# A change to a kernel

A Trainium2 kernel in Tile for eight cores. Each change is traced through the code before it is run; then its result is given, and at the end why.

## The inputs

From the reference program:

~~~python
kernel_name = 'mk_rec_standalone_d1_rec_r8_745814'
_drawn_inputs = setup_float32
def setup_float32(seed: int=0):
    np.random.seed(seed)
    _w = jnp.asarray
    def _rec_inputs():
        import jax
        import jax.numpy as jnp
        _rk = jax.random.key(0)
        r_x0 = -0.000292821 + 1.00034 * jax.random.normal(jax.random.fold_in(_rk, 1), (512, 32, 64), jnp.float32)
        return r_x0
    r_x0 = _rec_inputs()
    def _L0_rec_setup():
        import jax, jax.numpy as jnp
        import numpy as np
        B, M, D = (256, 32, 64)
        SIZES = (128, 128, 128)
        def _cin(x0, Ws, bs):
            h = x0
            outs = []
            n = len(Ws)
            for i in range(n):
                H = h.shape[1]
                Wk = Ws[i].reshape(Ws[i].shape[0], H, M)
                xk = jax.nn.relu(jnp.einsum('bhd,bmd,ohm->bod', h, x0, Wk) + bs[i][None, :, None])
                if i != n - 1:
                    half = xk.shape[1] // 2
                    outs.append(xk[:, :half])
                    h = xk[:, half:]
                else:
                    outs.append(xk)
            return jnp.concatenate([o.sum(axis=-1) for o in outs], axis=1)
        key = jax.random.key(0)
        ks = jax.random.split(key, 7)
        x0 = jax.random.normal(ks[0], (B, M, D), dtype=jnp.float32)
        inp = {'x0': x0}
        prev = M
        for i, s in enumerate(SIZES):
            inp[f'W{i + 1}'] = jax.random.normal(ks[1 + 2 * i], (s, prev * M), dtype=jnp.float32) * 0.05
            inp[f'b{i + 1}'] = jnp.zeros((s,), dtype=jnp.float32)
            prev = s // 2 if i != len(SIZES) - 1 else s
        return inp
    _L0_rec_all = _L0_rec_setup()
    _L0_rec_in = {k: v for k, v in _L0_rec_all.items() if k in ('W1', 'b1', 'W2', 'b2', 'W3', 'b3')}
    del _L0_rec_all
    return {'r_x0': r_x0, 'L0_rec_W1': _L0_rec_in['W1'], 'L0_rec_b1': _L0_rec_in['b1'], 'L0_rec_W2': _L0_rec_in['W2'], 'L0_rec_b2': _L0_rec_in['b2'], 'L0_rec_W3': _L0_rec_in['W3'], 'L0_rec_b3': _L0_rec_in['b3']}
def setup_float32(seed=0):
    import zlib
    import numpy as np
    out = dict(_drawn_inputs(seed))
    spreads = {'L0_rec_b1': (0.0, 0.34), 'L0_rec_b2': (0.0, 0.398), 'L0_rec_b3': (0.0, 0.358)}
    factors = {}
    for name, (base, spread) in spreads.items():
        noise = np.random.default_rng([zlib.crc32(name.encode()), seed]).standard_normal(out[name].shape)
        drawn = base * np.exp(spread * noise) if base else spread * noise
        out[name] = jnp.asarray(drawn.astype(out[name].dtype))
    for name, factor in factors.items():
        out[name] = (out[name] * factor).astype(out[name].dtype)
    return out
def setup_inputs():
    return {k: jnp.asarray(v).astype(jnp.bfloat16) for k, v in setup_float32(0).items()}
~~~

## The kernel

This version passes the check below.

~~~python
import concourse.bass as bass
from concourse import mybir
from concourse.masks import make_identity
BF = mybir.dt.bfloat16
F32 = mybir.dt.float32
ALU = mybir.AluOpType
ACT = mybir.ActivationFunctionType
AX = mybir.AxisListType
NCH = 8
CW = 512
def input_shard_spec():
    return {"r_x0": (("core_a", "core_b", "hbm"), None, None)}
def view(t, off, dims):
    base = t[:]
    return bass.AP(base.tensor, base.offset + off, [list(base.ap[0])] + [list(d) for d in dims])
def kernel(tc, ins, outs):
    nc = tc.nc
    with (
        tc.sbuf_pool(name="const", bufs=1) as cp,
        tc.sbuf_pool(name="bp", bufs=4) as bp,
        tc.sbuf_pool(name="b1p", bufs=3) as b1p,
        tc.sbuf_pool(name="zp", bufs=9) as zp,
        tc.sbuf_pool(name="zgp", bufs=10) as zgp,
        tc.sbuf_pool(name="ap", bufs=3) as ap_,
        tc.psum_pool(name="ps1", bufs=4) as ps1,
        tc.psum_pool(name="ps2", bufs=1) as ps2,
        tc.psum_pool(name="ps3", bufs=1) as ps3,
        tc.psum_pool(name="psb", bufs=2) as psb,
        tc.tile_pool(name="dram", bufs=1, space=bass.MemoryType.DRAM) as dp,
        tc.manual_schedule(),
        nc.allow_low_precision(reason="bf16 operands; sums are fp32 inside, stored at output precision"),
    ):
        body(tc, nc, ins, outs, cp, bp, b1p, zp, zgp, ap_, ps1, ps2, ps3, psb, dp)
def body(tc, nc, ins, outs, cp, bp, b1p, zp, zgp, ap_, ps1, ps2, ps3, psb, dp):
    x, out = ins["r_x0"], outs[0]
    W1, W2, W3 = ins["L0_rec_W1"], ins["L0_rec_W2"], ins["L0_rec_W3"]
    xt = x[:, :, :].rearrange("b m d -> m b d")
    xm = dp.tile([48, 4096], BF, name="xm")
    A1 = cp.tile([128, 4096], BF, name="A1")
    xs0 = cp.tile([32, CW], BF, name="xs0")
    xr0 = cp.tile([128, 2, CW], BF, name="xr0")
    xr1 = cp.tile([128, 2, CW], BF, name="xr1")
    zr = cp.tile([128, 2, CW], BF, name="zr")
    w1 = cp.tile([128, 48, 32], BF, name="w1")
    w2 = cp.tile([128, 4096], BF, name="w2")
    w3 = cp.tile([128, 4096], BF, name="w3")
    braw = cp.tile([128, 3], BF, name="braw")
    bias = cp.tile([128, 3], F32, name="bias")
    ident = cp.tile([128, 128], BF, name="ident")
    id2 = cp.tile([128, 64], BF, name="id2")
    E = cp.tile([128, 4, 128], BF, name="E")
    S = cp.tile([32, 4, 128], BF, name="S")
    I4 = cp.tile([32, 128], BF, name="I4")
    xs = cp.tile([32, CW], BF, name="xs")
    wd = cp.tile([128, 32, 48], BF, name="wd")
    V = cp.tile([128, 20, 32], BF, name="V")
    w1T = cp.tile([128, 5, 128], BF, name="w1T")
    wT = [cp.tile([128, 16, 128], BF, name=f"wT{i}") for i in range(2)]
    acc12 = cp.tile([128, 64], BF, name="acc12")
    acc3 = cp.tile([128, 64], F32, name="acc3")
    acc3b = cp.tile([128, 64], BF, name="acc3b")
    xmf = xm[:, :]
    def bd(v, d=64):
        return v.rearrange("m (b d) -> m b d", d=64)
    def xrows(row, dims, lo, n):
        return bass.AP(xmf.tensor, xmf.offset + row * 4096 + lo, [list(d) for d in dims] + [[1, n]])
    xc0 = xt[:, 0:8]
    nc.scalar.dma_start(out=w1[:, 0:32, :], in_=W1[:, :])
    nc.sync.dma_start(out=bd(xs[:]), in_=xc0)
    nc.sync.dma_start(out=bd(xm[0:32, 0:1024]), in_=xt[:, 0:16])
    nc.scalar.dma_start(out=bd(xs0[0:16, :]), in_=xc0[16:32])
    nc.sync.dma_start(out=bd(xm[32:48, 0:1024]), in_=xt[0:16, 0:16])
    nc.scalar.dma_start(out=bd(xs0[16:32, :]), in_=xc0[0:16])
    nc.sync.dma_start(out=w2[:, 2032:4080], in_=W2[:, :])
    nc.scalar.preload_act_table(ACT.Relu)
    warm = cp.tile([128, CW], BF, name="warm")
    nc.vector.memset(warm[:], 0.0)
    nc.gpsimd.memset(ident[:], 0.0)
    make_identity(nc, ident[:], nomemset=True)
    for i, n in enumerate(("L0_rec_b1", "L0_rec_b2", "L0_rec_b3")):
        nc.gpsimd.dma_start(out=braw[:, i : i + 1], in_=ins[n][:].unsqueeze(1))
    pw = ps2.tile([128, CW], F32, name="p2")
    for _ in range(6):
        nc.tensor.matmul(pw[:], warm[:, 0:128], warm[:], start=True, stop=True)
    nc.vector.tensor_reduce(
        out=id2[:, 0:32], in_=ident[:].rearrange("p (r c) -> p c r", r=4), axis=AX.X, op=ALU.add
    )
    nc.vector.tensor_copy(out=id2[:, 32:64], in_=id2[:, 0:32])
    idb = id2[0:32, :]
    nc.vector.tensor_copy(
        out=S[:].rearrange("p t (g i) -> p t g i", g=4),
        in_=bass.AP(idb.tensor, idb.offset, [list(idb.ap[0]), [4, 4], [1, 4], [1, 32]]),
    )
    nc.vector.tensor_copy(
        out=I4[:].rearrange("p (g i) -> p g i", g=4),
        in_=id2[0:32, 0:32].unsqueeze(1).broadcast_to([32, 4, 32]),
    )
    for r in range(2):
        rs = slice(32 * r, 32 * r + 32)
        src = ident[rs, :]
        src = bass.AP(src.tensor, src.offset + 36 * r, [list(src.ap[0]), [1, 4], [16, 2], [0, 64]])
        dst = E[rs].rearrange("p k (j h) -> p k j h", j=2)
        nc.gpsimd.tensor_copy(out=dst, in_=src)
    A2 = [None] * NCH
    A3 = [None] * NCH
    S12 = [None] * NCH
    B = [None] * NCH
    B1 = [None] * NCH
    P1 = [None] * NCH
    Z1 = [None] * NCH
    pa = psb.tile([128, CW], F32, name="pb")
    nc.tensor.matmul(pa[:], I4[:], xs[:], start=True, stop=True, tile_position=(0, 0))
    pb1 = [ps1.tile([128, CW], F32, name="p1") for _ in range(4)]
    for t in range(4):
        nc.tensor.matmul(pb1[t][:], S[:, t], xs[:], start=True, stop=True, tile_position=(0, 0))
    z = zp.tile([128, 4, CW], BF, name="z")
    b1 = b1p.tile([128, 4, CW], BF, name="b1")
    nc.scalar.copy(out=A1[:, 0:CW], in_=pa[:])
    for t in (2, 3):
        nc.scalar.copy(out=b1[:, t], in_=pb1[t][:])
    nc.gpsimd.tensor_tensor(out=z[:, 3], in0=A1[:, 0:CW], in1=b1[:, 3], op=ALU.mult)
    Z1[0] = z
    nc.vector.tensor_copy(out=w1[:, 32:48, :], in_=w1[:, 0:16, :])
    nc.vector.tensor_copy(out=wd[:, :, 0:32], in_=w1[:, 0:32, :])
    nc.vector.tensor_copy(out=wd[:, :, 32:48], in_=w1[:, 0:32, 0:16])
    nc.vector.tensor_tensor(
        out=V[:, 1:16, :], in0=view(wd, 1, [[1, 15], [49, 32]]), in1=view(w1, 32, [[32, 15], [33, 32]]), op=ALU.add
    )
    nc.vector.tensor_copy(out=V[:, 0, :], in_=view(wd, 0, [[49, 32]]))
    nc.vector.tensor_copy(out=V[:, 16:20, :], in_=view(wd, 16, [[0, 4], [49, 32]]))
    for t in (0, 1):
        nc.vector.tensor_tensor(out=z[:, t], in0=A1[:, 0:CW], in1=pb1[t][:], op=ALU.mult)
    nc.vector.tensor_tensor(out=z[:, 2], in0=A1[:, 0:CW], in1=b1[:, 2], op=ALU.mult)
    nc.vector.tensor_tensor(out=zr[0:32, 0], in0=xs[:], in1=xs0[:], op=ALU.mult)
    pt = psb.tile([128, 1024], BF, name="pb")
    for t in range(5):
        nc.tensor.transpose(
            pt[:, 128 * t : 128 * t + 128], V[:, 4 * t : 4 * t + 4, :].rearrange("p s i -> p (s i)"), ident[:]
        )
    nc.scalar.copy(out=w1T[:], in_=pt[:, 0:640].rearrange("p (t o) -> p t o", o=128))
    def load_l1(c):
        lo = c * CW
        nc.sync.dma_start(out=A1[:, lo : lo + CW], in_=xrows(0, [[0, 4], [4096, 32]], lo, CW))
        b1 = b1p.tile([128, 4, CW], BF, name="b1")
        for t in range(4):
            nc.sync.dma_start(out=b1[:, t], in_=xrows(4 * t, [[4096, 4], [4096, 32]], lo, CW))
        B1[c] = b1
    def load_b(c, hfs=(0, 1)):
        lo = c * CW
        if B[c] is None:
            B[c] = bp.tile([128, 16, CW], BF, name="b")
        for hf in hfs:
            for j in range(2):
                nc.sync.dma_start(
                    out=B[c][64 * j : 64 * j + 64, 8 * hf : 8 * hf + 8],
                    in_=xrows(16 * j + 8 * hf, [[0, 64], [4096, 8]], lo, CW),
                )
    def load_xr(q):
        for xr, row in ((xr0, 0), (xr1, 16)):
            nc.sync.dma_start(out=xr[:, q], in_=xrows(row, [[CW, 4], [4096, 32]], 4 * q * CW, CW))
    def sel_b(c, ks):
        if B[c] is None:
            B[c] = bp.tile([128, 16, CW], BF, name="b")
        for k in ks:
            r, kk = divmod(k, 4)
            rs = slice(32 * r, 32 * r + 32)
            p = psb.tile([128, CW], F32, name="pb")
            nc.tensor.matmul(
                p[:], E[rs, kk], A1[rs, c * CW : (c + 1) * CW], start=True, stop=True, tile_position=(32 * r, 0)
            )
            nc.scalar.copy(out=B[c][:, k], in_=p[:])
    def rem_mm(c):
        g, q = c % 4, c // 4
        P1[c] = ps1.tile([128, CW], F32, name="p1")
        rs = slice(32 * g, 32 * g + 32)
        nc.tensor.matmul(P1[c][:], w1T[rs, 4], zr[rs, q], start=True, stop=False, tile_position=(32 * g, 0))
    def rem(q, cs):
        nc.vector.tensor_tensor(out=zr[:, q], in0=xr0[:, q], in1=xr1[:, q], op=ALU.mult)
        for c in cs:
            rem_mm(c)
    def z1(c):
        lo = c * CW
        z = zp.tile([128, 4, CW], BF, name="z")
        nc.vector.tensor_tensor(
            out=z[:], in0=A1[:, lo : lo + CW].unsqueeze(1).broadcast_to([128, 4, CW]), in1=B1[c][:], op=ALU.mult
        )
        Z1[c] = z
    def l1(c):
        p = P1[c]
        for t in range(4):
            nc.tensor.matmul(p[:], w1T[:, t], Z1[c][:, t], start=False, stop=t == 3)
        a2 = ap_.tile([128, CW], BF, name="a2")
        s12 = ap_.tile([128, CW], BF, name="s12")
        nc.scalar.activation(a2[0:64], p[64:128], ACT.Relu, bias=bias[64:128, 0:1])
        nc.scalar.activation(a2[64:128], p[64:128], ACT.Relu, bias=bias[64:128, 0:1])
        nc.scalar.activation(s12[0:64], p[0:64], ACT.Relu, bias=bias[0:64, 0:1])
        A2[c], S12[c] = a2, s12
    def prods(c, a, npool, order=tuple(range(0, 16, 4))):
        nd = 16 - npool
        zs = []
        for k in range(nd, 16):
            zg = zgp.tile([128, CW], BF, name="zg")
            nc.gpsimd.tensor_tensor(out=zg[:], in0=a[:], in1=B[c][:, k], op=ALU.mult)
            zs.append((k, zg[:]))
        zd = []
        k = 0
        while k < nd:
            n = min(4, nd - k)
            z = zp.tile([128, 4, CW], BF, name="z")
            nc.vector.tensor_tensor(
                out=z[:, 0:n], in0=a[:].unsqueeze(1).broadcast_to([128, n, CW]), in1=B[c][:, k : k + n], op=ALU.mult
            )
            zd += [(k + i, z[:, i]) for i in range(n)]
            k += n
        return zd + zs
    Z2 = [None] * NCH
    Z3 = [None] * NCH
    def l2(c):
        p = ps2.tile([128, CW], F32, name="p2")
        for i, (k, zz) in enumerate(Z2[c]):
            nc.tensor.matmul(p[:], wT[0][:, k], zz, start=i == 0, stop=i == 15)
        a3 = ap_.tile([128, CW], BF, name="a3")
        nc.scalar.activation(a3[0:64], p[64:128], ACT.Relu, bias=bias[64:128, 1:2])
        nc.scalar.activation(a3[64:128], p[64:128], ACT.Relu, bias=bias[64:128, 1:2])
        nc.scalar.activation(S12[c][64:128], p[0:64], ACT.Relu, bias=bias[0:64, 1:2])
        A3[c] = a3
    def l3(c):
        p = ps3.tile([128, CW], F32, name="p3")
        for i, (k, zz) in enumerate(Z3[c]):
            nc.tensor.matmul(p[:], wT[1][:, k], zz, start=i == 0, stop=i == 15)
        r = ap_.tile([128, CW], BF, name="r3")
        for b in range(8):
            nc.scalar.activation(
                r[:, 64 * b : 64 * b + 64], p[:, 64 * b : 64 * b + 64], ACT.Relu,
                bias=bias[:, 2:3], accum_out=acc3[:, 8 * c + b : 8 * c + b + 1],
            )
    def red(c):
        nc.vector.tensor_reduce(
            out=acc12[:, 8 * c : 8 * c + 8], in_=S12[c][:].rearrange("p (b d) -> p b d", d=64), axis=AX.X, op=ALU.add
        )
    def wprep(i, dve):
        w, T = (w2, w3)[i], wT[i]
        if dve:
            nc.vector.tensor_copy(out=w[:, 0:2032], in_=w[:, 2032:4064])
        else:
            nc.gpsimd.tensor_copy(out=w[:, 0:2032], in_=w[:, 2032:4064])
        for hf in range(2):
            pt = psb.tile([128, 1024], BF, name="pb")
            for kk in range(8):
                k = 8 * hf + kk
                nc.tensor.transpose(pt[:, 128 * kk : 128 * kk + 128], w[:, k : k + 32 * 127 + 1 : 32], ident[:])
            dst, src = T[:, 8 * hf : 8 * hf + 8], pt[:].rearrange("p (t o) -> p t o", o=128)
            if dve:
                nc.vector.tensor_copy(out=dst, in_=src)
            else:
                nc.scalar.copy(out=dst, in_=src)
    nc.vector.tensor_copy(out=bias[:], in_=braw[:])
    load_b(0, (1,))
    load_l1(1)
    nc.sync.dma_start(out=bd(xm[0:32, 1024:4096]), in_=xt[:, 16:64])
    nc.sync.dma_start(out=bd(xm[32:48, 1024:4096]), in_=xt[0:16, 16:64])
    load_b(1, (1,))
    load_xr(0)
    nc.sync.dma_start(out=w3[:, 2032:4080], in_=W3[:, :])
    load_l1(2)
    load_b(2)
    sel_b(0, range(0, 3))
    rem_mm(0)
    l1(0)
    wprep(0, True)
    sel_b(0, range(3, 8))
    Z2[0] = prods(0, A2[0], 4)
    z1(1)
    rem(0, (1, 2, 3))
    l1(1)
    sel_b(1, range(0, 8))
    load_l1(3)
    load_xr(1)
    z1(2)
    wprep(1, False)
    every = [cp.tile([48, 8, 256], BF, name="every0"), cp.tile([16, 8, 256], BF, name="every1")]
    fins = [cp.tile([48, 256], BF, name="fin0"), cp.tile([16, 256], BF, name="fin1")]
    def finish(i, lo, n):
        nc.vector.tensor_copy(out=acc3b[:, lo : lo + n], in_=acc3[:, lo : lo + n])
        pf = psb.tile([128, 1024], BF, name="pb")
        nc.tensor.transpose(pf[0:n, 0:128], acc12[:, lo : lo + n], ident[:])
        nc.tensor.transpose(pf[0:n, 128:256], acc3b[:, lo : lo + n], ident[:])
        nc.vector.tensor_copy(out=fins[i][:], in_=pf[0:n, 0:256])
    def send(cc, i):
        inc = cc.remote_dma_broadcast_einops(
            every[i][:], fins[i][:], remote_sem=cc.sems[i], repeat="R p f -> S p R f"
        )
        cc.wait_inc(cc.sems[i], inc, acquire=[every[i][:]])
    def store(i, lo, n):
        nc.sync.dma_start(out=out[:, :].rearrange("(r p) f -> p r f", r=8)[lo : lo + n], in_=every[i][:])
    def period(p):
        if p >= 1:
            Z3[p - 1] = prods(p - 1, A3[p - 1], 3)
        if p < NCH:
            l2(p)
        if p + 3 < NCH:
            z1(p + 3)
        if p + 1 < NCH:
            Z2[p + 1] = prods(p + 1, A2[p + 1], 4)
        if p >= 1:
            red(p - 1)
        if p + 3 < NCH:
            load_b(p + 3)
        if p + 4 < NCH:
            load_l1(p + 4)
        if p + 2 < NCH:
            if p + 2 == 4:
                rem(1, (4, 5, 6, 7))
            l1(p + 2)
        if p >= 1:
            l3(p - 1)
    for p in range(NCH - 1):
        period(p)
    with tc.collective(replica_groups=[list(range(8))], shared_outs=[every[0][:], every[1][:]], sems=2) as cc:
        finish(0, 0, 48)
        send(cc, 0)
        store(0, 0, 48)
        period(NCH - 1)
        Z3[7] = prods(7, A3[7], 3)
        red(7)
        l3(7)
        finish(1, 48, 16)
        send(cc, 1)
        store(1, 48, 16)
~~~

## The check

Each version is built for the chip and then run in the instruction-level simulator with its race detector on. The run must end, and the outputs must be finite and agree with the reference within bounds. A version can fail by a data race, a semaphore race, a deadlock, NaN or inf, wrong values, a read of memory that it has not written, or a refusal by the build. The simulator fills memory that was never written with NaN and refuses most reads of bytes that still belong to an earlier tile. Tile gives a tile its slot at its first write; tiles of one tag take their slots in the order in which the code first writes them, while other ready work may be reordered; a deadlock over slots is found when the kernel is built.

## Change 1, to the kernel above

~~~diff
--- before.py
+++ after.py
@@ -23,23 +23,22 @@
         tc.sbuf_pool(name="zgp", bufs=10) as zgp,
         tc.sbuf_pool(name="ap", bufs=3) as ap_,
         tc.psum_pool(name="ps1", bufs=4) as ps1,
-        tc.psum_pool(name="ps2", bufs=1) as ps2,
-        tc.psum_pool(name="ps3", bufs=1) as ps3,
-        tc.psum_pool(name="psb", bufs=2) as psb,
+        tc.psum_pool(name="psb", bufs=4) as psb,
         tc.tile_pool(name="dram", bufs=1, space=bass.MemoryType.DRAM) as dp,
         tc.manual_schedule(),
         nc.allow_low_precision(reason="bf16 operands; sums are fp32 inside, stored at output precision"),
     ):
-        body(tc, nc, ins, outs, cp, bp, b1p, zp, zgp, ap_, ps1, ps2, ps3, psb, dp)
-def body(tc, nc, ins, outs, cp, bp, b1p, zp, zgp, ap_, ps1, ps2, ps3, psb, dp):
+        body(tc, nc, ins, outs, cp, bp, b1p, zp, zgp, ap_, ps1, psb, dp)
+def body(tc, nc, ins, outs, cp, bp, b1p, zp, zgp, ap_, ps1, psb, dp):
     x, out = ins["r_x0"], outs[0]
     W1, W2, W3 = ins["L0_rec_W1"], ins["L0_rec_W2"], ins["L0_rec_W3"]
     xt = x[:, :, :].rearrange("b m d -> m b d")
     xm = dp.tile([48, 4096], BF, name="xm")
     A1 = cp.tile([128, 4096], BF, name="A1")
-    xs0 = cp.tile([32, CW], BF, name="xs0")
+    xr01 = cp.tile([32, 2, CW], BF, name="xr01")
     xr0 = cp.tile([128, 2, CW], BF, name="xr0")
     xr1 = cp.tile([128, 2, CW], BF, name="xr1")
+    zr01 = cp.tile([32, 2, CW], BF, name="zr01")
     zr = cp.tile([128, 2, CW], BF, name="zr")
     w1 = cp.tile([128, 48, 32], BF, name="w1")
     w2 = cp.tile([128, 4096], BF, name="w2")
@@ -48,10 +47,11 @@
     bias = cp.tile([128, 3], F32, name="bias")
     ident = cp.tile([128, 128], BF, name="ident")
     id2 = cp.tile([128, 64], BF, name="id2")
-    E = cp.tile([128, 4, 128], BF, name="E")
-    S = cp.tile([32, 4, 128], BF, name="S")
-    I4 = cp.tile([32, 128], BF, name="I4")
-    xs = cp.tile([32, CW], BF, name="xs")
+    E = cp.tile([128, 8, 128], BF, name="E")
+    S = cp.tile([128, 4, 128], BF, name="S")
+    I4 = cp.tile([128, 128], BF, name="I4")
+    xs = cp.tile([128, CW], BF, name="xs")
+    warm = cp.tile([128, CW], BF, name="warm")
     wd = cp.tile([128, 32, 48], BF, name="wd")
     V = cp.tile([128, 20, 32], BF, name="V")
     w1T = cp.tile([128, 5, 128], BF, name="w1T")
@@ -64,43 +64,6 @@
         return v.rearrange("m (b d) -> m b d", d=64)
     def xrows(row, dims, lo, n):
         return bass.AP(xmf.tensor, xmf.offset + row * 4096 + lo, [list(d) for d in dims] + [[1, n]])
-    xc0 = xt[:, 0:8]
-    nc.scalar.dma_start(out=w1[:, 0:32, :], in_=W1[:, :])
-    nc.sync.dma_start(out=bd(xs[:]), in_=xc0)
-    nc.sync.dma_start(out=bd(xm[0:32, 0:1024]), in_=xt[:, 0:16])
-    nc.scalar.dma_start(out=bd(xs0[0:16, :]), in_=xc0[16:32])
-    nc.sync.dma_start(out=bd(xm[32:48, 0:1024]), in_=xt[0:16, 0:16])
-    nc.scalar.dma_start(out=bd(xs0[16:32, :]), in_=xc0[0:16])
-    nc.sync.dma_start(out=w2[:, 2032:4080], in_=W2[:, :])
-    nc.scalar.preload_act_table(ACT.Relu)
-    warm = cp.tile([128, CW], BF, name="warm")
-    nc.vector.memset(warm[:], 0.0)
-    nc.gpsimd.memset(ident[:], 0.0)
-    make_identity(nc, ident[:], nomemset=True)
-    for i, n in enumerate(("L0_rec_b1", "L0_rec_b2", "L0_rec_b3")):
-        nc.gpsimd.dma_start(out=braw[:, i : i + 1], in_=ins[n][:].unsqueeze(1))
-    pw = ps2.tile([128, CW], F32, name="p2")
-    for _ in range(6):
-        nc.tensor.matmul(pw[:], warm[:, 0:128], warm[:], start=True, stop=True)
-    nc.vector.tensor_reduce(
-        out=id2[:, 0:32], in_=ident[:].rearrange("p (r c) -> p c r", r=4), axis=AX.X, op=ALU.add
-    )
-    nc.vector.tensor_copy(out=id2[:, 32:64], in_=id2[:, 0:32])
-    idb = id2[0:32, :]
-    nc.vector.tensor_copy(
-        out=S[:].rearrange("p t (g i) -> p t g i", g=4),
-        in_=bass.AP(idb.tensor, idb.offset, [list(idb.ap[0]), [4, 4], [1, 4], [1, 32]]),
-    )
-    nc.vector.tensor_copy(
-        out=I4[:].rearrange("p (g i) -> p g i", g=4),
-        in_=id2[0:32, 0:32].unsqueeze(1).broadcast_to([32, 4, 32]),
-    )
-    for r in range(2):
-        rs = slice(32 * r, 32 * r + 32)
-        src = ident[rs, :]
-        src = bass.AP(src.tensor, src.offset + 36 * r, [list(src.ap[0]), [1, 4], [16, 2], [0, 64]])
-        dst = E[rs].rearrange("p k (j h) -> p k j h", j=2)
-        nc.gpsimd.tensor_copy(out=dst, in_=src)
     A2 = [None] * NCH
     A3 = [None] * NCH
     S12 = [None] * NCH
@@ -108,36 +71,12 @@
     B1 = [None] * NCH
     P1 = [None] * NCH
     Z1 = [None] * NCH
-    pa = psb.tile([128, CW], F32, name="pb")
-    nc.tensor.matmul(pa[:], I4[:], xs[:], start=True, stop=True, tile_position=(0, 0))
-    pb1 = [ps1.tile([128, CW], F32, name="p1") for _ in range(4)]
-    for t in range(4):
-        nc.tensor.matmul(pb1[t][:], S[:, t], xs[:], start=True, stop=True, tile_position=(0, 0))
-    z = zp.tile([128, 4, CW], BF, name="z")
-    b1 = b1p.tile([128, 4, CW], BF, name="b1")
-    nc.scalar.copy(out=A1[:, 0:CW], in_=pa[:])
-    for t in (2, 3):
-        nc.scalar.copy(out=b1[:, t], in_=pb1[t][:])
-    nc.gpsimd.tensor_tensor(out=z[:, 3], in0=A1[:, 0:CW], in1=b1[:, 3], op=ALU.mult)
-    Z1[0] = z
-    nc.vector.tensor_copy(out=w1[:, 32:48, :], in_=w1[:, 0:16, :])
-    nc.vector.tensor_copy(out=wd[:, :, 0:32], in_=w1[:, 0:32, :])
-    nc.vector.tensor_copy(out=wd[:, :, 32:48], in_=w1[:, 0:32, 0:16])
-    nc.vector.tensor_tensor(
-        out=V[:, 1:16, :], in0=view(wd, 1, [[1, 15], [49, 32]]), in1=view(w1, 32, [[32, 15], [33, 32]]), op=ALU.add
-    )
-    nc.vector.tensor_copy(out=V[:, 0, :], in_=view(wd, 0, [[49, 32]]))
-    nc.vector.tensor_copy(out=V[:, 16:20, :], in_=view(wd, 16, [[0, 4], [49, 32]]))
-    for t in (0, 1):
-        nc.vector.tensor_tensor(out=z[:, t], in0=A1[:, 0:CW], in1=pb1[t][:], op=ALU.mult)
-    nc.vector.tensor_tensor(out=z[:, 2], in0=A1[:, 0:CW], in1=b1[:, 2], op=ALU.mult)
-    nc.vector.tensor_tensor(out=zr[0:32, 0], in0=xs[:], in1=xs0[:], op=ALU.mult)
-    pt = psb.tile([128, 1024], BF, name="pb")
-    for t in range(5):
-        nc.tensor.transpose(
-            pt[:, 128 * t : 128 * t + 128], V[:, 4 * t : 4 * t + 4, :].rearrange("p s i -> p (s i)"), ident[:]
-        )
-    nc.scalar.copy(out=w1T[:], in_=pt[:, 0:640].rearrange("p (t o) -> p t o", o=128))
+    Z2 = [None] * NCH
+    Z3 = [None] * NCH
+    def stage_x(lo, hi):
+        b = slice(lo // 64, hi // 64)
+        nc.sync.dma_start(out=bd(xm[0:32, lo:hi]), in_=xt[:, b])
+        nc.sync.dma_start(out=bd(xm[32:48, lo:hi]), in_=xt[0:16, b])
     def load_l1(c):
         lo = c * CW
         nc.sync.dma_start(out=A1[:, lo : lo + CW], in_=xrows(0, [[0, 4], [4096, 32]], lo, CW))
@@ -155,29 +94,28 @@
                     out=B[c][64 * j : 64 * j + 64, 8 * hf : 8 * hf + 8],
                     in_=xrows(16 * j + 8 * hf, [[0, 64], [4096, 8]], lo, CW),
                 )
-    def load_xr(q):
-        for xr, row in ((xr0, 0), (xr1, 16)):
-            nc.sync.dma_start(out=xr[:, q], in_=xrows(row, [[CW, 4], [4096, 32]], 4 * q * CW, CW))
     def sel_b(c, ks):
-        if B[c] is None:
-            B[c] = bp.tile([128, 16, CW], BF, name="b")
         for k in ks:
-            r, kk = divmod(k, 4)
-            rs = slice(32 * r, 32 * r + 32)
             p = psb.tile([128, CW], F32, name="pb")
-            nc.tensor.matmul(
-                p[:], E[rs, kk], A1[rs, c * CW : (c + 1) * CW], start=True, stop=True, tile_position=(32 * r, 0)
-            )
+            nc.tensor.matmul(p[:], E[:, k], A1[:, c * CW : (c + 1) * CW], start=True, stop=True)
             nc.scalar.copy(out=B[c][:, k], in_=p[:])
-    def rem_mm(c):
-        g, q = c % 4, c // 4
+    def rem_mm(c, g, zz):
         P1[c] = ps1.tile([128, CW], F32, name="p1")
         rs = slice(32 * g, 32 * g + 32)
-        nc.tensor.matmul(P1[c][:], w1T[rs, 4], zr[rs, q], start=True, stop=False, tile_position=(32 * g, 0))
-    def rem(q, cs):
-        nc.vector.tensor_tensor(out=zr[:, q], in0=xr0[:, q], in1=xr1[:, q], op=ALU.mult)
-        for c in cs:
-            rem_mm(c)
+        nc.tensor.matmul(P1[c][:], w1T[rs, 4], zz, start=True, stop=False, tile_position=(32 * g, 0))
+    def rem01(c):
+        nc.vector.tensor_tensor(
+            out=zr01[:, c], in0=A1[0:32, c * CW : (c + 1) * CW], in1=xr01[:, c], op=ALU.mult
+        )
+    def load_xr(q, c, n):
+        for xr, row in ((xr0, 0), (xr1, 16)):
+            nc.sync.dma_start(out=xr[0 : 32 * n, q], in_=xrows(row, [[CW, n], [4096, 32]], c * CW, CW))
+    def rem(q, c, n):
+        nc.vector.tensor_tensor(
+            out=zr[0 : 32 * n, q], in0=xr0[0 : 32 * n, q], in1=xr1[0 : 32 * n, q], op=ALU.mult
+        )
+        for g in range(n):
+            rem_mm(c + g, g, zr[32 * g : 32 * g + 32, q])
     def z1(c):
         lo = c * CW
         z = zp.tile([128, 4, CW], BF, name="z")
@@ -190,44 +128,48 @@
         for t in range(4):
             nc.tensor.matmul(p[:], w1T[:, t], Z1[c][:, t], start=False, stop=t == 3)
         a2 = ap_.tile([128, CW], BF, name="a2")
-        s12 = ap_.tile([128, CW], BF, name="s12")
         nc.scalar.activation(a2[0:64], p[64:128], ACT.Relu, bias=bias[64:128, 0:1])
         nc.scalar.activation(a2[64:128], p[64:128], ACT.Relu, bias=bias[64:128, 0:1])
-        nc.scalar.activation(s12[0:64], p[0:64], ACT.Relu, bias=bias[0:64, 0:1])
-        A2[c], S12[c] = a2, s12
-    def prods(c, a, npool, order=tuple(range(0, 16, 4))):
+        A2[c] = a2
+    def s1(c):
+        s12 = ap_.tile([128, CW], BF, name="s12")
+        nc.scalar.activation(s12[0:64], P1[c][0:64], ACT.Relu, bias=bias[0:64, 0:1])
+        S12[c] = s12
+    def prod_v(c, a, ks):
+        n, k = len(ks), ks[0]
+        z = zp.tile([128, 4, CW], BF, name="z")
+        nc.vector.tensor_tensor(
+            out=z[:, 0:n], in0=a[:].unsqueeze(1).broadcast_to([128, n, CW]), in1=B[c][:, k : k + n], op=ALU.mult
+        )
+        return [(k + i, z[:, i]) for i in range(n)]
+    def prod_g(c, a, k):
+        zg = zgp.tile([128, CW], BF, name="zg")
+        nc.gpsimd.tensor_tensor(out=zg[:], in0=a[:], in1=B[c][:, k], op=ALU.mult)
+        return [(k, zg[:])]
+    def prods(c, a, npool):
         nd = 16 - npool
-        zs = []
+        zs, zd = [], []
         for k in range(nd, 16):
-            zg = zgp.tile([128, CW], BF, name="zg")
-            nc.gpsimd.tensor_tensor(out=zg[:], in0=a[:], in1=B[c][:, k], op=ALU.mult)
-            zs.append((k, zg[:]))
-        zd = []
-        k = 0
-        while k < nd:
-            n = min(4, nd - k)
-            z = zp.tile([128, 4, CW], BF, name="z")
-            nc.vector.tensor_tensor(
-                out=z[:, 0:n], in0=a[:].unsqueeze(1).broadcast_to([128, n, CW]), in1=B[c][:, k : k + n], op=ALU.mult
-            )
-            zd += [(k + i, z[:, i]) for i in range(n)]
-            k += n
+            zs += prod_g(c, a, k)
+        for k in range(0, nd, 4):
+            zd += prod_v(c, a, range(k, min(k + 4, nd)))
         return zd + zs
-    Z2 = [None] * NCH
-    Z3 = [None] * NCH
-    def l2(c):
-        p = ps2.tile([128, CW], F32, name="p2")
-        for i, (k, zz) in enumerate(Z2[c]):
-            nc.tensor.matmul(p[:], wT[0][:, k], zz, start=i == 0, stop=i == 15)
+    def macs(p, w, zz, between):
+        for i, (k, z) in enumerate(zz):
+            nc.tensor.matmul(p[:], wT[w][:, k], z, start=i == 0, stop=i == 15)
+            if i in between:
+                between[i]()
+    def l2(c, between={}):
+        p = psb.tile([128, CW], F32, name="pb")
+        macs(p, 0, Z2[c], between)
         a3 = ap_.tile([128, CW], BF, name="a3")
         nc.scalar.activation(a3[0:64], p[64:128], ACT.Relu, bias=bias[64:128, 1:2])
         nc.scalar.activation(a3[64:128], p[64:128], ACT.Relu, bias=bias[64:128, 1:2])
         nc.scalar.activation(S12[c][64:128], p[0:64], ACT.Relu, bias=bias[0:64, 1:2])
         A3[c] = a3
-    def l3(c):
-        p = ps3.tile([128, CW], F32, name="p3")
-        for i, (k, zz) in enumerate(Z3[c]):
-            nc.tensor.matmul(p[:], wT[1][:, k], zz, start=i == 0, stop=i == 15)
+    def l3(c, between={}):
+        p = psb.tile([128, CW], F32, name="pb")
+        macs(p, 1, Z3[c], between)
         r = ap_.tile([128, CW], BF, name="r3")
         for b in range(8):
             nc.scalar.activation(
@@ -238,46 +180,124 @@
         nc.vector.tensor_reduce(
             out=acc12[:, 8 * c : 8 * c + 8], in_=S12[c][:].rearrange("p (b d) -> p b d", d=64), axis=AX.X, op=ALU.add
         )
-    def wprep(i, dve):
-        w, T = (w2, w3)[i], wT[i]
-        if dve:
-            nc.vector.tensor_copy(out=w[:, 0:2032], in_=w[:, 2032:4064])
-        else:
-            nc.gpsimd.tensor_copy(out=w[:, 0:2032], in_=w[:, 2032:4064])
-        for hf in range(2):
-            pt = psb.tile([128, 1024], BF, name="pb")
-            for kk in range(8):
-                k = 8 * hf + kk
-                nc.tensor.transpose(pt[:, 128 * kk : 128 * kk + 128], w[:, k : k + 32 * 127 + 1 : 32], ident[:])
-            dst, src = T[:, 8 * hf : 8 * hf + 8], pt[:].rearrange("p (t o) -> p t o", o=128)
-            if dve:
-                nc.vector.tensor_copy(out=dst, in_=src)
-            else:
-                nc.scalar.copy(out=dst, in_=src)
-    nc.vector.tensor_copy(out=bias[:], in_=braw[:])
+    def wtrans(i, hf):
+        w = (w2, w3)[i]
+        pt = psb.tile([128, 1024], BF, name="pb")
+        for kk in range(8):
+            k = 8 * hf + kk
+            nc.tensor.transpose(pt[:, 128 * kk : 128 * kk + 128], w[:, k : k + 32 * 127 + 1 : 32], ident[:])
+        return pt
+    def wcopy(i, hf, pt, eng):
+        eng(out=wT[i][:, 8 * hf : 8 * hf + 8], in_=pt[:].rearrange("p (t o) -> p t o", o=128))
+    nc.scalar.dma_start(out=w1[:, 0:32, :], in_=W1[:, :])
+    nc.sync.dma_start(out=bd(xs[0:32, :]), in_=xt[:, 0:8])
+    stage_x(0, 1024)
+    nc.scalar.preload_act_table(ACT.Relu)
+    nc.sync.dma_start(out=w2[:, 2032:4080], in_=W2[:, :])
+    nc.sync.dma_start(out=xr01[:].rearrange("p c n -> p (c n)"), in_=xrows(16, [[4096, 32]], 0, 1024))
+    load_l1(1)
     load_b(0, (1,))
-    load_l1(1)
-    nc.sync.dma_start(out=bd(xm[0:32, 1024:4096]), in_=xt[:, 16:64])
-    nc.sync.dma_start(out=bd(xm[32:48, 1024:4096]), in_=xt[0:16, 16:64])
+    stage_x(1024, 2048)
     load_b(1, (1,))
-    load_xr(0)
     nc.sync.dma_start(out=w3[:, 2032:4080], in_=W3[:, :])
     load_l1(2)
-    load_b(2)
+    load_xr(0, 2, 2)
+    load_b(2, (1,))
+    load_l1(3)
+    stage_x(2048, 4096)
+    nc.vector.memset(warm[:], 0.0)
+    nc.gpsimd.memset(ident[:], 0.0)
+    make_identity(nc, ident[:], nomemset=True)
+    nc.vector.memset(xs[32:64, :], 0.0)
+    nc.vector.memset(xs[64:128, :], 0.0)
+    nc.vector.memset(S[:], 0.0)
+    nc.vector.memset(I4[:], 0.0)
+    for i, n in enumerate(("L0_rec_b1", "L0_rec_b2", "L0_rec_b3")):
+        nc.gpsimd.dma_start(out=braw[:, i : i + 1], in_=ins[n][:].unsqueeze(1))
+    pw = psb.tile([128, CW], F32, name="pb")
+    for _ in range(6):
+        nc.tensor.matmul(pw[:], warm[:, 0:128], warm[:], start=True, stop=True)
+    nc.vector.tensor_reduce(
+        out=id2[:, 0:32], in_=ident[:].rearrange("p (r c) -> p c r", r=4), axis=AX.X, op=ALU.add
+    )
+    nc.vector.tensor_copy(out=id2[:, 32:64], in_=id2[:, 0:32])
+    idb = id2[0:32, :]
+    nc.vector.tensor_copy(
+        out=I4[0:32].rearrange("p (g i) -> p g i", g=4),
+        in_=id2[0:32, 0:32].unsqueeze(1).broadcast_to([32, 4, 32]),
+    )
+    nc.vector.tensor_copy(
+        out=S[0:32].rearrange("p t (g i) -> p t g i", g=4),
+        in_=bass.AP(idb.tensor, idb.offset, [list(idb.ap[0]), [4, 4], [1, 4], [1, 32]]),
+    )
+    nc.gpsimd.memset(E[:], 0.0)
+    src = ident[0:32, :]
+    src = bass.AP(src.tensor, src.offset, [list(src.ap[0]), [1, 8], [16, 2], [0, 64]])
+    nc.gpsimd.tensor_copy(out=E[0:32].rearrange("p k (j h) -> p k j h", j=2), in_=src)
+    pa = psb.tile([128, CW], F32, name="pb")
+    nc.tensor.matmul(pa[:], I4[:], xs[:], start=True, stop=True)
+    pb1 = [ps1.tile([128, CW], F32, name="p1") for _ in range(4)]
+    for t in range(4):
+        nc.tensor.matmul(pb1[t][:], S[:, t], xs[:], start=True, stop=True)
+    z = zp.tile([128, 4, CW], BF, name="z")
+    b1 = cp.tile([128, 2, CW], BF, name="b10")
+    nc.scalar.copy(out=A1[:, 0:CW], in_=pa[:])
+    for t in (2, 3):
+        nc.scalar.copy(out=b1[:, t - 2], in_=pb1[t][:])
+    Z1[0] = z
+    nc.vector.tensor_copy(out=w1[:, 32:48, :], in_=w1[:, 0:16, :])
+    nc.vector.tensor_copy(out=wd[:, :, 0:32], in_=w1[:, 0:32, :])
+    nc.vector.tensor_copy(out=wd[:, :, 32:48], in_=w1[:, 0:32, 0:16])
+    nc.vector.tensor_tensor(
+        out=V[:, 1:16, :], in0=view(wd, 1, [[1, 15], [49, 32]]), in1=view(w1, 32, [[32, 15], [33, 32]]), op=ALU.add
+    )
+    nc.vector.tensor_copy(out=V[:, 0, :], in_=view(wd, 0, [[49, 32]]))
+    nc.vector.tensor_copy(out=V[:, 16:20, :], in_=view(wd, 16, [[0, 4], [49, 32]]))
+    for t in (0, 1):
+        nc.vector.tensor_tensor(out=z[:, t], in0=A1[:, 0:CW], in1=pb1[t][:], op=ALU.mult)
+    nc.vector.tensor_tensor(
+        out=z[:, 2:4], in0=A1[:, 0:CW].unsqueeze(1).broadcast_to([128, 2, CW]), in1=b1[:], op=ALU.mult
+    )
+    rem01(0)
+    nc.vector.tensor_copy(out=bias[:], in_=braw[:])
+    pt = psb.tile([128, 1024], BF, name="pb")
+    for t in range(5):
+        nc.tensor.transpose(
+            pt[:, 128 * t : 128 * t + 128], V[:, 4 * t : 4 * t + 4, :].rearrange("p s i -> p (s i)"), ident[:]
+        )
+    nc.scalar.copy(out=w1T[:], in_=pt[:, 0:640].rearrange("p (t o) -> p t o", o=128))
+    nc.gpsimd.tensor_copy(out=w2[:, 0:2032], in_=w2[:, 2032:4064])
     sel_b(0, range(0, 3))
-    rem_mm(0)
+    rem_mm(0, 0, zr01[:, 0])
     l1(0)
-    wprep(0, True)
-    sel_b(0, range(3, 8))
-    Z2[0] = prods(0, A2[0], 4)
+    rem01(1)
     z1(1)
-    rem(0, (1, 2, 3))
+    pt0 = wtrans(0, 0)
+    sel_b(0, range(3, 4))
+    wcopy(0, 0, pt0, nc.vector.tensor_copy)
+    pt1 = wtrans(0, 1)
+    zA = prod_v(0, A2[0], range(0, 4))
+    wcopy(0, 1, pt1, nc.vector.tensor_copy)
+    rem_mm(1, 0, zr01[:, 1])
+    sel_b(0, range(4, 6))
     l1(1)
-    sel_b(1, range(0, 8))
-    load_l1(3)
-    load_xr(1)
-    z1(2)
-    wprep(1, False)
+    sel_b(0, range(6, 8))
+    s1(0)
+    zC = prod_v(0, A2[0], range(8, 12))
+    zB = prod_v(0, A2[0], range(4, 8))
+    zD = prod_v(0, A2[0], range(12, 13))
+    zP = sum((prod_g(0, A2[0], k) for k in range(13, 16)), [])
+    Z2[0] = zA + zC + zB + zD + zP
+    l2(0, {4: lambda: sel_b(1, (0,)), 7: lambda: sel_b(1, (1,)), 10: lambda: sel_b(1, (2,)), 12: lambda: sel_b(1, (3,))})
+    s1(1)
+    sel_b(1, range(4, 8))
+    zP = sum((prod_g(1, A2[1], k) for k in range(13, 16)), [])
+    zC = prod_v(1, A2[1], range(8, 12))
+    zA = prod_v(1, A2[1], range(0, 4))
+    zD = prod_v(1, A2[1], range(12, 13))
+    nc.vector.tensor_copy(out=w3[:, 0:2032], in_=w3[:, 2032:4064])
+    zB = prod_v(1, A2[1], range(4, 8))
+    Z2[1] = zC + zA + zD + zB + zP
     every = [cp.tile([48, 8, 256], BF, name="every0"), cp.tile([16, 8, 256], BF, name="every1")]
     fins = [cp.tile([48, 256], BF, name="fin0"), cp.tile([16, 256], BF, name="fin1")]
     def finish(i, lo, n):
@@ -293,28 +313,37 @@
         cc.wait_inc(cc.sems[i], inc, acquire=[every[i][:]])
     def store(i, lo, n):
         nc.sync.dma_start(out=out[:, :].rearrange("(r p) f -> p r f", r=8)[lo : lo + n], in_=every[i][:])
+    def w3prep():
+        pt0 = wtrans(1, 0)
+        wcopy(1, 0, pt0, nc.scalar.copy)
+        pt1 = wtrans(1, 1)
+        wcopy(1, 1, pt1, nc.vector.tensor_copy)
     def period(p):
-        if p >= 1:
-            Z3[p - 1] = prods(p - 1, A3[p - 1], 3)
-        if p < NCH:
-            l2(p)
-        if p + 3 < NCH:
-            z1(p + 3)
+        if p == 1:
+            rem(0, 2, 2)
+            z1(2)
+        Z3[p - 1] = prods(p - 1, A3[p - 1], 4)
+        if p == 3:
+            rem(1, 4, 4)
+        if p + 1 < NCH:
+            l1(p + 1)
+            s1(p + 1)
+        l2(p, {11: w3prep} if p == 1 else {})
+        if p == 1:
+            sel_b(2, range(8))
         if p + 1 < NCH:
             Z2[p + 1] = prods(p + 1, A2[p + 1], 4)
-        if p >= 1:
-            red(p - 1)
+        if p + 2 < NCH:
+            z1(p + 2)
+        red(p - 1)
+        if p + 2 < NCH:
+            load_b(p + 2)
+        if p == 1:
+            load_xr(1, 4, 4)
         if p + 3 < NCH:
-            load_b(p + 3)
-        if p + 4 < NCH:
-            load_l1(p + 4)
-        if p + 2 < NCH:
-            if p + 2 == 4:
-                rem(1, (4, 5, 6, 7))
-            l1(p + 2)
-        if p >= 1:
-            l3(p - 1)
-    for p in range(NCH - 1):
+            load_l1(p + 3)
+        l3(p - 1)
+    for p in range(1, NCH - 1):
         period(p)
     with tc.collective(replica_groups=[list(range(8))], shared_outs=[every[0][:], every[1][:]], sems=2) as cc:
         finish(0, 0, 48)
~~~

### Trace

1. Hunks in order.
   - Pools: `ps2`, `ps3` removed, `psb` becomes 4 slots; tag `pb` now also takes the `l2`/`l3` accumulators and `pw`.
   - Tiles: `xs0` out; `xr01`, `zr01` in; `E` 8 columns; `S`, `I4`, `xs` go to 128 partitions; `b10` in the const pool.
   - The prologue moves to the end and is reordered; `stage_x` stages `xm` in three column ranges.
   - `sel_b` and the chunk 0 matmuls become K=128 without `tile_position`.
   - `rem_mm(c, g, zz)`, `rem01`, `load_xr(q, c, n)`, `rem(q, c, n)` split the remainder as chunks 0, 1, then 2–3, then 4–7.
   - `s1` split from `l1`; `prod_v`/`prod_g`; `macs` with callbacks; `wprep` split into `wtrans`/`wcopy`.
   - `period` starts at 1, with lookaheads one shorter.

2. Space. PSUM: `ps1` 4 banks plus `psb` 4 banks is 8, and each tile is 2 KiB (512 fp32 or 1024 bf16). It fits exactly. SBUF per partition: the const tiles come to about 69.3 KB (A1, w2, w3 8192 each; xr01, xr0, xr1, zr01, zr, E, b10 2048 each; w1, wd 3072 each; wT 8192; every 8192; the others small). The pools are bp 65536, b1p 12288, zp 36864, zgp 10240, ap 4 tags × 3 × 1024 = 12288, together 137216. The total is about 206.5 KB of 212992 bytes, the figure the Trainium skill's SBUF page gives as ≈208 KiB. More than 6 KB remains.

3. K=128 operands: can an unwritten partition bring NaN into a product with zero? `xs[0:32]` is loaded, and `xs[32:64]`, `xs[64:128]` are memset. `S`, `I4` and `E` are memset whole before their first 32 partitions are filled. `A1[:, 0:CW]` comes from all 128 partitions of `pa`; other chunks load 4×32 rows in `load_l1`. Every operand byte is written.

4. Is `E` the right selector? Source `[1, 8], [16, 2], [0, 64]` from `ident[0:32]` gives E[i,k,j,h] = 1 where i = k+16j. `load_b` puts row 16j+8hf+kk in half j, the same mapping. The largest column is 7+16 = 23. The copy on Pool comes after the memset of the same tile. Values agree.

5. Coverage of B. `load_b(0|1|2,(1,))` fills k 8–15. `sel_b(0)` runs 0–2, 3, 4–5, 6–7. `sel_b(1)` runs 0–3 inside `l2(0)`, then 4–7. `sel_b(2, range(8))` precedes `Z2[2]` in period 1. `B[c]` exists before each `sel_b`, so the removed None test does no harm. `load_b(3)` in period 1 precedes `Z2[3]` in period 2. All 16 columns are covered.

6. DRAM. `stage_x(0,1024)` precedes `xr01`, `load_l1(1)`, `load_b(0)`, which read columns below 1024. `stage_x(1024,2048)` precedes `load_b(1,(1,))` (512–1023), `load_l1(2)`, `load_xr(0,2,2)` (1024–2047), `load_b(2)`, `load_l1(3)`. `stage_x(2048,4096)` precedes `load_xr(1,4,4)` and `load_l1(4)`. Rows reach 16+31 = 47 of 48. All of these are accesses to one DRAM tile, where the RAW edges are tracked. Nothing is read before it is staged.

7. Remainder values. `zr01[:, c]` = rows 0–31 of A1 times rows 16–47, which is x_i·x_(i+16 mod 32), as `zr` was. `w1T[:,4]` holds four copies from `V[:,16:20]`. For `rem(0,2,2)`, g = 0,1 use partitions 0–63, which is what `load_xr(0,2,2)` writes; `rem(1,4,4)` uses all 128. The two inputs of `rem01` start in partition 0 both, so the quadrant warning on the Vector engine page is met.

8. Slots of `p1`. The four `pb1` tiles come first; their slots come free with the z products on Vector and the copies on Scalar, all earlier. At period 3, P1[4..7] need P1[0..3]. P1[4] is opened before `l1(4)`. Splitting out `s1` only prolongs P1[0] to before `l2(0)`. No cycle.

9. Could `pb` deadlock in the prologue? Order: pw, pa, pt, k0, k1, k2, pt0, k3, pt1, k4, k5, k6, k7, p. In strict rotation k5 needs pt0, freed by a Vector copy behind `z1(1)`, which needs only loads. k7 needs pt1, freed behind `zA`; `zA` needs A2[0] and k0–k3, whose Scalar copies precede k6. `l1(1)` needs `z1(1)` and `rem01(1)`. No backward edge appears.

10. Callbacks in the accumulation. In `l2(0)` the accumulator `p` holds one slot while `sel_b(1)` uses three others. In `l2(1)`, after i = 11, `w3prep` takes two. Does a `start=True` or a transpose in the middle clear the open group's bits? The Trainium skill's PSUM page limits the clearing to the bank written, and each tile is its own bank. Vector's pt1 copy waits on PE's first 12 matmuls, whose operands zC, zA, zD and 3 of zB were issued on Vector earlier. Scalar's pt0 copy precedes the a3 activations, as on PE. It closes.

11. Product orders. Z2[0]: 0–3, 8–11, 4–7, 12, 13–15 = 16 entries. Z2[1]: 8–11, 0–3, 12, 4–7, 13–15 = 16. With npool 4: 12+4; with 3 (Z3[7]): 4+4+4+1+3. `start` at 0 and `stop` at 15 hold, and each k carries its own weight slice.

12. Slots of `z` (9). Order: Z1[0], Z1[1], zA, zC, zB, zD, then four of Z2[1]; the tenth needs Z1[0], read by `l1(0)`. Period 1: z1(2) needs Z1[1]; Z3[0]'s three need zA, zC, zB, read by `l2(0)`; Z2[2]'s need zD, then Z1[2], read by `l1(2)`, and one of Z2[1], read by `l2(1)`, issued before. Middle period: 3+3+1 tiles; Z2[p+1]'s third needs Z1[p+1], read by `l1(p+1)` earlier in the same period; Z3's third needs Z3[p-1], read by `l3(p-1)`. Closed.

13. Slots of `zg` (10). 3+3+4 = 10 by Z3[0]; Z2[2]'s four need Z2[0]'s three and one of Z2[1], freed by `l2(1)` ahead. In steady state Z2[p] 4 + Z3[p-1] 4, then Z2[p+1] takes two free and two from `l2(p)`. PE never waits on these new products in order to finish `l2(p)`.

14. Other tags. S12[p+1] needs S12[p-2], reduced in period p-1. `bp`: load_b(4) in period 2 needs B[0], last read by Z3[0] in period 1. `b1p`: B1[1..3] fill 3 slots; load_l1(4) needs B1[1], read by `z1(1)`. `z1(3)` in period 1 reads `load_l1(3)`; `z1(7)` at p = 5 reads `load_l1(7)` from p = 4. `a2` and `a3` rotate over 3.

15. Weights. `w2[:, 0:2032]` is copied on Pool before `wtrans(0,..)`, `w3` on Vector before period 1. Columns read reach 15+4064 = 4079, written by the loads. `wT[0]` is complete before `l2(0)`, `wT[1]` before `l3(0)`.

16. Tail. Periods 1–6 give `red` and `l3` for 0–5, the 48 columns of `finish(0,0,48)`. Period 7 does 6, then the trailing lines do 7. The collective's semaphores are unchanged; `pf` writes only the rows it reads.

17. Forecast. No fault was found. The riskiest new access is the shared `pb` tag with accumulators held open across `between`; it is closed by distinct banks and by the producers in `zC`, `zA`, `zD`, `zB` being issued before `w3prep`'s Vector copy. The version is expected to pass.

Verdict before the run: it passes the check (chance of passing: 87 in 100).

### Result

The version passed the check.

## Why change 1 passed

A near version deadlocked:

~~~text
concourse.bass_interp.DeadlockException: Deadlock detected!
Tile b1_226 (needed by I-228, InstTensorCopy from kernel.py::246) is waiting for a slot of tag 'b1' (without tag= or offset=, a tile's tag is its name) of pool 'b1p' (bufs=3); all of that tag's slots are held by b1_157, b1_172, b1_183.
If the tiles on a line above must be live at the same time, raise bufs= for their tag or give some of them another tag.
Core 0, ins I-229, InstTensorCopy from kernel.py::246 deadlocked waiting for instruction I-228, InstTensorCopy from kernel.py::246 to start in instruction I-229
[cut]
~~~

From that version to this one:

~~~diff
--- before.py
+++ after.py
@@ -241,8 +241,8 @@
         nc.tensor.matmul(pb1[t][:], S[:, t], xs[:], start=True, stop=True)
     z = zp.tile([128, 4, CW], BF, name="z")
-    b1 = b1p.tile([128, 4, CW], BF, name="b1")
+    b1 = cp.tile([128, 2, CW], BF, name="b10")
     nc.scalar.copy(out=A1[:, 0:CW], in_=pa[:])
     for t in (2, 3):
-        nc.scalar.copy(out=b1[:, t], in_=pb1[t][:])
+        nc.scalar.copy(out=b1[:, t - 2], in_=pb1[t][:])
     Z1[0] = z
     nc.vector.tensor_copy(out=w1[:, 32:48, :], in_=w1[:, 0:16, :])
@@ -257,5 +257,5 @@
         nc.vector.tensor_tensor(out=z[:, t], in0=A1[:, 0:CW], in1=pb1[t][:], op=ALU.mult)
     nc.vector.tensor_tensor(
-        out=z[:, 2:4], in0=A1[:, 0:CW].unsqueeze(1).broadcast_to([128, 2, CW]), in1=b1[:, 2:4], op=ALU.mult
+        out=z[:, 2:4], in0=A1[:, 0:CW].unsqueeze(1).broadcast_to([128, 2, CW]), in1=b1[:], op=ALU.mult
     )
     rem01(0)
~~~

The place that could most easily have broken is the first write of chunk 0's `b1` copies. In this version every `load_l1(1)`, `load_l1(2)`, `load_l1(3)` stands before the prologue's compute, so the three slots of `b1p` (bufs=3) are first written by B1[1], B1[2] and B1[3]. Each slot comes free only when `z1(c)` has read it, and `z1(1)` stands after chunk 0's products.

The line that keeps it right is `b1 = cp.tile([128, 2, CW], BF, name="b10")`: chunk 0's copies get a tile of their own in the const pool, outside the tag.

The near version had `b1 = b1p.tile([128, 4, CW], BF, name="b1")` there. Its message names b1_226 as waiting and b1_157, b1_172, b1_183 as the holders; those are the chunks of `load_l1(1)`, `load_l1(2)` and `load_l1(3)`, the only tiles of that tag written earlier in the code. The copy `nc.scalar.copy(out=b1[:, t], in_=pb1[t][:])` then wanted a fourth slot. `z1(1)` sits behind chunk 0's product on Vector, which needs that copy, so no holder was released.

In the kernel before the change, chunk 0's tile was written before `load_l1(1)`, so it took the first slot. The rule, from the statement of the check and the message: a tag has `bufs` slots, given at first write in code order.

On a chip. No chip run of this version is shown, and a pass in the simulator leaves that open.

The trace in hindsight. The forecast was right. Step 14 decided it: "B1[1..3] fill 3 slots; load_l1(4) needs B1[1]" is the count that holds, but it leaves out that `b10` is what keeps chunk 0 out of the tag. Step 17 ranked the shared `pb` tag as riskiest; the near version shows `b1` was the tight one.

The count in step 10 holds: the first 12 entries of `zC + zA + zD + zB + zP` are 4 + 4 + 1 + 3. Step 12 is false in one clause, "Z3's third needs Z3[p-1], read by `l3(p-1)`": period p writes Z3[p-1] itself, and with 7 tiles a period over 9 slots its third tile takes the slot of the first tile of Z3[p-2], read by `l3(p-2)` in the period before. As written the clause would make the tile wait for its own reader; with the right index it closes. Step 8 is too narrow where it says that splitting out `s1` "only prolongs P1[0]": `s1(1)` stands after `l2(0)`, so P1[1] is held longer too, still well before `rem(1, 4, 4)` in period 3 needs its slot.

The pass settles the slot doubts of steps 8, 9, 12 and 13 for the build.

To carry over. When loads are moved ahead of a prologue that writes a tile of the same tag, recount that tag's first writes in the new code order against `bufs`, and check that a holder's reader does not stand behind the waiting write.
